# A change to a kernel

A Trainium2 kernel in Tile for eight cores. Each change is traced through the code before it is run; then its result is given, and at the end why.

## The inputs

From the reference program:

~~~python
kernel_name = 'mk_adj_preln_d4_adj_r2_6d8cc0'
~~~

The reference program's inputs, by name, type and shape, before any split over the cores:

~~~text
x: bfloat16 [64, 128, 64]
adj: bfloat16 [64, 128, 128]
L1_gnn_W1: bfloat16 [128, 192]
L1_gnn_b1: bfloat16 [192]
L1_gnn_W2: bfloat16 [192, 64]
L1_gnn_b2: bfloat16 [64]
L2_gnn_gamma: bfloat16 [64]
L2_gnn_beta: bfloat16 [64]
L2_gnn_W: bfloat16 [64, 64]
L2_gnn_b: bfloat16 [64]
L3_gnn_W: bfloat16 [64, 64]
L3_gnn_a: bfloat16 [128, 1]
~~~

## The kernel

This version passes the check below.

~~~python
from concourse import mybir, bass
from concourse.libnrt import PhysicalAddress, get_dma_mask_from_physical, logical_to_physical_core_id
F32 = mybir.dt.float32
BF = mybir.dt.bfloat16
I32 = mybir.dt.int32
OP = mybir.AluOpType
AF = mybir.ActivationFunctionType
X = mybir.AxisListType.X
X_ = X
NG = 8
NP = 4
SHARD = ("core_a", "core_b", "hbm")
ALL = [list(range(8))]
CHUNKS = [
    [(0, 4, 128)],
    [(4, 4, 128)],
    [(8, 4, 128)],
    [(12, 4, 128)],
    [(16, 3, 92), (19, 4, 50)],
    [(23, 12, 16)],
]
POOLED = [(2, 1), (2, 2), (2, 3), (3, 0), (3, 1), (3, 2), (3, 3)]
TAIL = (
    "0A 0L 0K w4 w4 0B 0N 1L 1A 1B 0R 0X 0H 0T_ 1N 0C_ 0Z1 1X 1R 0r1 1H 0Z0 0l1 0m1 1M 1T_ 1K 0W_ 0r0 0l0 0m0 0M w1 "
    "1C_ 0e1 1Z0 1Z1 1r0 1l0 0e0 1r1 0P1 w1 0j1 1m0 1l1 0P0 0j0 1m1 0w 1e0 1e1 0Y0 0Y1 0v 1P0 0y 1j0 1W_ 1P1 0q 1w "
    "1j1 1Y0 0E 1Y1 0o 1v0 1v1 1y0 1E0 1y1 1q0 1q1 1E1 1o0 1o1 "
).split()
def input_shard_spec():
    return {"x": (SHARD, None, None), "adj": (SHARD, None, None)}
def kernel(tc, ins, outs):
    nc = tc.nc
    V, S, G, T = nc.vector, nc.scalar, nc.gpsimd, nc.tensor
    goff = {}
    cw = []
    e = 0
    for ch in CHUNKS:
        c0 = e
        for (s0, ns, n) in ch:
            goff[s0] = e
            e += ns * n
        cw.append((c0, e - c0))
    E = e
    cnt = [sum(ns for ch in CHUNKS for (s0, ns, n) in ch if n > j) for j in range(128)]
    HS = [slice(0, 4), slice(4, 8)]
    with tc.tile_pool(name="c", bufs=1) as C, \
            tc.tile_pool(name="w", bufs=2) as W, \
            tc.tile_pool(name="tp", bufs=4) as TP, \
            tc.tile_pool(name="dr", bufs=1, space=bass.MemoryType.DRAM) as DR, \
            tc.psum_pool(name="pg", bufs=5) as PG, \
            tc.psum_pool(name="ps", bufs=2) as PS, \
            tc.psum_pool(name="pr", bufs=1) as PR:
        early = [True]
        def ps(shape, dt=F32):
            return (PG if early[0] else PS).tile(shape, dt, tag="G", name="ps")
        def mm(out, lhsT, rhs, **kw):
            for q in (slice(0, 64), slice(64, 128)):
                T.matmul(out[q], lhsT=lhsT[:, q], rhs=rhs, **kw)
        def tr(out, in_):
            for q in (slice(0, 64), slice(64, 128)):
                T.transpose(out[q], in_[:, q], ident[:])
        S.preload_act_table_set("natural_log_exp_and_others")
        ones = C.tile([128, 128], BF, name="ones")
        V.memset(ones[:], 1.0)
        c128 = C.tile([128, 128], BF, name="c128")
        V.memset(c128[:], 128.0)
        inv128 = C.tile([128, 128], BF, name="inv128")
        V.memset(inv128[:], 1.0 / 128)
        eps = C.tile([128, 1], F32, name="eps")
        V.memset(eps[:], 1e-5)
        nwu = C.tile([128, 3, 128], BF, name="nwu")
        ident = C.tile([128, 128], BF, name="ident")
        G.affine_select(out=ident[:], in_=ones[:], compare_op=OP.is_equal, fill=0.0, base=0,
                        pattern=[[-1, 128]], channel_multiplier=1)
        pidx = C.tile([128, 1], F32, name="pidx")
        G.iota(pidx[:], pattern=[[0, 1]], base=0, channel_multiplier=1, allow_small_or_imprecise_dtypes=True)
        iota = C.tile([128, 128], BF, name="iota")
        G.iota(iota[:], pattern=[[1, 128]], base=0, channel_multiplier=0, allow_small_or_imprecise_dtypes=True)
        niota = C.tile([128, 128], BF, name="niota")
        tri = C.tile([128, 128], BF, name="tri")
        G.affine_select(out=tri[:], in_=ones[:], compare_op=OP.is_ge, fill=0.0, base=0,
                        pattern=[[1, 128]], channel_multiplier=-1)
        ncnt = C.tile([128, 128], BF, name="ncnt")
        j = 0
        while j < 128:
            k = j
            while k < 128 and cnt[k] == cnt[j]:
                k += 1
            V.memset(ncnt[:, j:k], -float(cnt[j]))
            j = k
        wv = C.tile([128, 512], BF, name="wv")
        V.memset(wv[:], 0.0)
        a_sb = C.tile([128, NG, 128], BF, name="a_sb")
        x0 = C.tile([128, NG, 64], BF, name="x0")
        adj, xin = ins["adj"], ins["x"]
        nc.sync.dma_start(out=a_sb[:, 0:4, :], in_=adj[0:4, :, :].rearrange("g j k -> j g k"))
        nc.sync.dma_start(out=x0[:], in_=xin[:, :, :].rearrange("g j f -> j g f"))
        nc.sync.dma_start(out=a_sb[:, 4:8, :], in_=adj[4:8, :, :].rearrange("g j k -> j g k"))
        w1d = ins["L1_gnn_W1"][:, :].rearrange("(t f) h -> f t h", t=2)
        w1s = C.tile([128, 2, 192], BF, name="w1s")
        nc.scalar.dma_start(out=w1s[0:64], in_=w1d)
        nc.scalar.dma_start(out=w1s[64:128], in_=w1d)
        for hh in range(2):
            nc.sync.dma_start(out=wv[64 * hh:64 * hh + 64, 192 * hh:192 * hh + 192], in_=w1d[:, 1, :])
        cols = C.tile([128, 4], BF, name="cols")
        b1 = ins["L1_gnn_b1"]
        col = lambda ap: ap.rearrange("(p o) -> p o", o=1)
        w2s = C.tile([128, 64], BF, name="w2s")
        w2c = C.tile([128, 2, 64], BF, name="w2c")
        V.memset(w2c[:], 0.0)
        V.memset(nwu[:], 0.0)
        bc = C.tile([128, 5, 64], BF, name="bc")
        wsm = C.tile([128, 2, 64], BF, name="wsm")
        with nc.allow_non_contiguous_dma(reason="parameter columns"):
            nc.sync.dma_start(out=cols[:, 0:1], in_=col(b1[0:128]))
            nc.sync.dma_start(out=w2s[:], in_=ins["L1_gnn_W2"][0:128, :])
            for hh in range(2):
                nc.sync.dma_start(out=w2c[64 * hh:64 * hh + 64, hh, :], in_=ins["L1_gnn_W2"][128:192, :])
            nc.sync.dma_start(out=bc[:, 0, :], in_=ins["L1_gnn_b2"][:].unsqueeze(0).to_broadcast([128, 64]))
            nc.sync.dma_start(out=bc[:, 4, :], in_=b1[128:192].unsqueeze(0).to_broadcast([128, 64]))
            nc.sync.dma_start(out=bc[:, 1, :], in_=ins["L2_gnn_b"][:].unsqueeze(0).to_broadcast([128, 64]))
            nc.sync.dma_start(out=bc[:, 2:4, :], in_=ins["L3_gnn_a"][:, :].rearrange("(t f) o -> o t f", t=2).to_broadcast([128, 2, 64]))
            for hh in range(2):
                q = slice(64 * hh, 64 * hh + 64)
                nc.sync.dma_start(out=cols[q, 2:3], in_=col(ins["L2_gnn_gamma"][:]))
                nc.sync.dma_start(out=cols[q, 3:4], in_=col(ins["L2_gnn_beta"][:]))
                nc.sync.dma_start(out=wsm[q, 0, :], in_=ins["L2_gnn_W"][:, :])
                nc.sync.dma_start(out=wsm[q, 1, :], in_=ins["L3_gnn_W"][:, :])
        wsum = C.tile([128, 192], BF, name="wsum")
        nb1 = C.tile([128, 1], F32, name="nb1")
        w2n = C.tile([128, 64], BF, name="w2n")
        def wsums():
            G.tensor_tensor(wsum[:], w1s[:, 0, :], w1s[:, 1, :], OP.add)
            for hh in range(2):
                q = slice(64 * hh, 64 * hh + 64)
                G.tensor_copy(nwu[q, hh, :], wsum[q, 0:128])
                G.tensor_copy(nwu[q, 2, q], wsum[q, 128:192])
            G.tensor_scalar(nb1[:], cols[:, 0:1], -1.0, None, OP.mult)
            G.tensor_scalar(nb2[:, 0:2, :], bc[:, 4:5, :].to_broadcast([128, 2, 64]), -1.0 / 128, None, OP.mult)
            G.tensor_scalar(nb2[:, 2:4, :], bc[:, 0:1, :].to_broadcast([128, 2, 64]), -1.0 / 128, None, OP.mult)
            G.tensor_scalar(w2n[:], w2s[:], -1.0, None, OP.mult)
        def big(name):
            return C.tile([128, NG, 128], BF, name=name)
        m, at, mt, ct, pt, pm, mtp, rt, mbias, ast, asc = [big(n) for n in
            ("m", "at", "mt", "ct", "pt", "pm", "mtp", "rt", "mbias", "ast", "asc")]
        nemp = C.tile([128, NP, 3, 128], BF, name="nemp")
        ohs = [C.tile([128, 4, E], BF, name="oh%d" % h) for h in range(2)]
        key = C.tile([128, NG], F32, name="key")
        d = C.tile([128, NG], F32, name="d")
        rdeg = C.tile([128, NG], F32, name="rdeg")
        lnd = C.tile([128, NG], F32, name="lnd")
        sd = C.tile([128, NG], F32, name="sd")
        nrd = C.tile([128, NG], F32, name="nrd")
        viol = C.tile([128, 2], F32, name="viol")
        x1 = C.tile([128, NG, 64], F32, name="x1")
        def ln_stages(xt, gs, name, res, idx, eng=None):
            n = gs.stop - gs.start
            s = W.tile([128, n], F32, tag="ln_s%d" % n, name="ln_s")
            nm = W.tile([128, n], F32, tag="ln_m%d" % n, name="ln_m")
            xc = W.tile([128, n, 64], F32, tag="ln_xc%d" % n, name="ln_xc")
            sq = W.tile([128, n, 64], F32, tag="ln_sq%d" % n, name="ln_sq")
            v = W.tile([128, n], F32, tag="ln_v%d" % n, name="ln_v")
            r = W.tile([128, n], F32, tag="ln_r%d" % n, name="ln_r")
            h = W.tile([128, n, 64], BF, tag="ln_h" + name, name="ln_h", bufs=NG // n)
            res[idx] = h
            V.reduce_sum(s[:], xt[:, gs, :], axis=X)
            (eng or V).tensor_scalar(nm[:], s[:], -1.0 / 64, None, OP.mult)
            (eng or V).tensor_tensor(xc[:], xt[:, gs, :], nm[:].unsqueeze(2).to_broadcast([128, n, 64]), OP.add)
            yield
            S.activation(sq[:], xc[:], AF.Square, scale=0.125)
            yield
            V.reduce_sum(v[:], sq[:], axis=X)
            yield
            S.activation(r[:], v[:], AF.Ln, bias=eps[:, 0:1])
            S.activation(r[:], r[:], AF.Exp, scale=-0.5)
            yield
            V.scalar_tensor_tensor(h[:], xc[:], 0.0, r[:].unsqueeze(2).to_broadcast([128, n, 64]), OP.max, OP.mult)
        def ln_bn(xt, gs, n, name, res, idx, eng=None):
            st6 = W.tile([128, n, 6], F32, tag="lb_s%d" % n, name="lb_s")
            mv = W.tile([128, n, 2], F32, tag="lb_m%d" % n, name="lb_m")
            xc = W.tile([128, n, 64], F32, tag="ln_xc%d" % n, name="ln_xc")
            r = W.tile([128, n, 1], F32, tag="lb_r%d" % n, name="lb_r")
            h = W.tile([128, n, 64], BF, tag="ln_h" + name, name="ln_h", bufs=NG // n)
            res[idx] = h
            xs = xt[:, gs, :]
            for i in range(n):
                V.bn_stats(st6[:, i, :], xs[:, i, :])
            for i in range(n):
                V.bn_aggr(mv[:, i, :], st6[:, i, :])
            yield
            S.activation(r[:], mv[:, :, 1:2], AF.Ln, bias=eps[:, 0:1])
            S.activation(r[:], r[:], AF.Exp, scale=-0.5)
            yield
            (eng or V).tensor_tensor(xc[:], xs, mv[:, :, 0:1].to_broadcast([128, n, 64]), OP.subtract)
            yield
            yield
            V.scalar_tensor_tensor(h[:], xc[:], 0.0, r[:].to_broadcast([128, n, 64]), OP.max, OP.mult)
        def ln(xt, gs, name):
            res = [None]
            for _ in ln_stages(xt, gs, name, res, 0):
                pass
            return res[0]
        h0 = [None, None]
        h1 = [None, None]
        pk = [None, None]
        rvs = [None, None]
        wm = [None]
        def warm(*cols):
            if wm[0] is None:
                wm[0] = PR.tile([128, 4, 128], F32, tag="R", name="wm")
            for n in cols:
                mm(wm[0][:, 0:n // 128, :], ones[:], ones[:].unsqueeze(1).to_broadcast([128, n // 128, 128]),
                   start=True, stop=True, skip_group_check=True)
        def s_tr(h):
            p = ps([128, 4, 128], BF)
            for i in range(4):
                tr(p[:, i, :], a_sb[:, 4 * h + i, :])
            yield
            V.tensor_scalar(mt[:, HS[h], :], p[:], 0.0, None, OP.is_gt)
            yield
            S.copy(at[:, HS[h], :], p[:])
        def s_m(h):
            G.tensor_scalar(m[:, HS[h], :], a_sb[:, HS[h], :], 0.0, None, OP.is_gt)
        def s_pre(h):
            pk[h] = ps([128, 4, 128])
            mm(pk[h][:], inv128[:], niota[:].unsqueeze(1).to_broadcast([128, 4, 128]), start=True, stop=False, skip_group_check=True)
        def s_key(h):
            pc = PG.tile([128, 2, 4], F32, tag="G", name="pc")
            for i in range(4):
                mm(pc[:, 0, i:i + 1], mt[:, 4 * h + i, :], c128[:, 0:1], start=True, stop=True)
            mm(pk[h][:], c128[:], mt[:, HS[h], :], start=False, stop=True, skip_group_check=True)
            yield
            V.tensor_scalar(key[:, HS[h]], pc[:, 0, :], pidx[:, 0:1], None, OP.subtract)
        def s_ct(h):
            V.tensor_tensor(ct[:, HS[h], :], pk[h][:], key[:, HS[h]].unsqueeze(2).to_broadcast([128, 4, 128]), OP.is_lt)
        def s_pm(h):
            pc2 = ps([128, 4])
            for i in range(4):
                mm(pc2[:, i:i + 1], ct[:, 4 * h + i, :], ones[:, 0:1], start=True, stop=True)
            yield
            V.tensor_tensor(pm[:, HS[h], :], iota[:].unsqueeze(1).to_broadcast([128, 4, 128]),
                            pc2[:].unsqueeze(2).to_broadcast([128, 4, 128]), OP.is_equal)
        def s_mtp(h):
            p = ps([128, 4, 128])
            for i in range(4):
                mm(p[:, i, :], m[:, 4 * h + i, :], pm[:, 4 * h + i, :], start=True, stop=True)
            yield
            S.copy(mtp[:, HS[h], :], p[:])
        def s_rt(h):
            p = ps([128, 4, 128])
            mm(p[:], tri[:], mtp[:, HS[h], :], start=True, stop=True)
            yield
            V.tensor_tensor(rt[:, HS[h], :], p[:], mtp[:, HS[h], :], OP.mult)
        def struct_c(h):
            hs = HS[h]
            p = ps([128, 4, 128])
            mm(p[:], ones[:], mtp[:, hs, :], start=True, stop=False, skip_group_check=True)
            mm(p[:], inv128[:], ncnt[:].unsqueeze(1).to_broadcast([128, 4, 128]), start=False, stop=True, skip_group_check=True)
            yield
            pv = p[:].rearrange("p (a t) k -> p a t k", t=2)
            S.activation(nemp[:, 2 * h:2 * h + 2, 0:2, :], pv, AF.Relu, scale=-1.0)
            for i in range(2):
                q = slice(64 * i, 64 * i + 64)
                S.activation(nemp[q, 2 * h:2 * h + 2, 2, :], pv[q, :, i, :], AF.Relu, scale=-1.0)
            junk = W.tile([1, 512], BF, name="junkv")
            S.activation(junk[:], p[0:1].rearrange("p a k -> p (a k)"), AF.Relu, accum_out=viol[0:1, h:h + 1])
            yield
            G.tensor_copy(rsum[0:1, h:h + 1], viol[0:1, h:h + 1])
            rvs[h] = G.value_load(rsum[0:1, h:h + 1], min_val=0, max_val=65536)
        def pt_prep(h):
            p = ps([128, 4, 128], BF)
            for i in range(4):
                tr(p[:, i, :], pm[:, 4 * h + i, :])
            yield
            S.copy(pt[:, HS[h], :], p[:])
        def onehot(h, lo, hi, eng=None):
            for ch in CHUNKS:
                for (s0, ns, n) in ch:
                    for i in range(ns):
                        if lo <= s0 + i < hi:
                            o = goff[s0] + i * n
                            (eng or V).tensor_scalar(ohs[h][:, :, o:o + n], rt[:, HS[h], 0:n], float(s0 + i + 1), None, OP.is_equal)
        def lay0d(h):
            hs = HS[h]
            pd = PS.tile([128, 4], F32, tag="G", name="pd")
            for i in range(4):
                mm(pd[:, i:i + 1], at[:, 4 * h + i, :], ones[:, 0:1], start=True, stop=True)
            yield
            V.tensor_scalar(rdeg[:, hs], pd[:], 1.0, None, OP.max)
            V.reciprocal(rdeg[:, hs], rdeg[:, hs])
            S.copy(d[:, hs], pd[:])
        def lay0(h):
            hs = HS[h]
            p = ps([128, 4, 64])
            for i in range(4):
                mm(p[:, i, :], at[:, 4 * h + i, :], h0[h][:, i, :], start=True, stop=True)
            yield
            for i in range(4):
                g = 4 * h + i
                V.scalar_tensor_tensor(x1[:, g, :], p[:, i, :], rdeg[:, g:g + 1], x0[:, g, :], OP.mult, OP.add)
        x2 = C.tile([128, NG, 64], F32, name="x2")
        nvw = C.tile([128, NP, 512], BF, name="nvw")
        nva = nvw[:, :, 0:384].rearrange("p a (t h) -> p a t h", t=2)
        nb2 = C.tile([128, 4, 64], BF, name="nb2")
        nua = C.tile([128, NP, 3, 128], BF, name="nua")
        rsum = C.tile([128, 2], I32, name="rsum")
        dmk = DR.tile([128, 2, 128], BF, name="dmk")
        dnv = DR.tile([128, 2, 192], BF, name="dnv")
        acc = C.tile([128, 3, 128], F32, name="acc")
        resm = C.tile([128, 2, 128], BF, name="resm")
        KB = 16
        fmk = C.tile([128, KB * 256], BF, name="fmk")
        fnb = C.tile([128, 3, KB], BF, name="fnb")
        ft = C.tile([128, KB, 128], F32, name="ft")
        state = {}
        def setup_a_(pr):
            yield from setup_a(pr)
        def setup_b_(pr):
            yield from setup_b(pr)
        def setup_a(pr):
            gp = (2 * pr, 2 * pr + 1)
            hh = h1[pr // 2]
            l0 = (2 * pr) % 4
            pT = ps([128, 128], BF)
            tr(pT[:], hh[:, l0:l0 + 2, :].rearrange("p g f -> p (g f)"))
            pX = ps([128, 128])
            for i in range(2):
                T.matmul(pX[64 * i:64 * i + 64, :], lhsT=hh[:, l0 + i, :], rhs=pm[:, gp[i], :], start=True, stop=True)
            yield
            hT = W.tile([128, 128], BF, name="hT")
            S.copy(hT[:], pT[:])
            xp = W.tile([128, 128], BF, name="xp")
            S.copy(xp[:], pX[:])
            state[pr] = (hT, xp)
        def setup_b(pr):
            hT, xp = state[pr]
            pV = ps([128, 512])
            mm(pV[:], hT[:], wv[:], start=True, stop=False, skip_group_check=True)
            mm(pV[:, 128:192], ones[:], nb2[:, 0, :], start=False, stop=True, skip_group_check=True)
            mm(pV[:, 320:512], ones[:], nb2[:, 1:4, :], start=False, stop=True, skip_group_check=True)
            pU = ps([128, 3, 128])
            for t in range(3):
                mm(pU[:, t, :], nwu[:, t, :], xp[:], start=True, stop=True)
            yield
            S.activation(nvw[:, pr, :], pV[:], AF.Copy, scale=-1.0)
            vw = nvw[:, pr, 384:512].rearrange("p (g o) -> p g o", g=2)
            nu = nua[:, pr]
            S.activation(nu[:, 0:2, :], pU[:, 0:2, :], AF.Identity, bias=nb1[:, 0:1], scale=-1.0)
            S.activation(nu[:, 2, :], pU[:, 2, :], AF.Copy, scale=-1.0)
            state[pr] = (xp, vw)
        def fallback(pr, cr):
            gs = slice(2 * pr, 2 * pr + 2)
            G.tensor_tensor(resm[:], rt[:, gs, :], ncnt[:].unsqueeze(1).to_broadcast([128, 2, 128]), OP.add)
            G.tensor_scalar(resm[:], resm[:], 0.0, None, OP.is_gt)
            G.dma_start(out=dmk[:], in_=resm[:])
            G.dma_start(out=dnv[:], in_=nva[:, pr])
            G.memset(acc[:], 0.0)
            for k0 in range(0, 128, KB):
                G.dma_start(out=fmk[:], in_=dmk[k0:k0 + KB, :, :].rearrange("k g r -> (k g r)").unsqueeze(0).to_broadcast([128, KB * 256]))
                with nc.allow_non_contiguous_dma(reason="fallback columns"):
                    for i in range(2):
                        G.dma_start(out=fnb[:, i, :], in_=dnv[k0:k0 + KB, i, 0:128].rearrange("k h -> h k"))
                        G.dma_start(out=fnb[64 * i:64 * i + 64, 2, :], in_=dnv[k0:k0 + KB, i, 128:192].rearrange("k h -> h k"))
                fm = fmk[:].rearrange("p (k g r) -> p k g r", g=2, r=128)
                for t in range(3):
                    ub = nua[:, pr, t, :].unsqueeze(1).to_broadcast([128, KB, 128])
                    vb = fnb[:, t, :].unsqueeze(2).to_broadcast([128, KB, 128])
                    G.tensor_tensor(ft[:], vb, ub, OP.subtract)
                    G.tensor_scalar(ft[:], ft[:], 0.0, None, OP.max)
                    if t < 2:
                        G.tensor_tensor(ft[:], ft[:], vb, OP.subtract)
                        G.tensor_tensor(ft[:], ft[:], fm[:, :, t, :], OP.mult)
                    else:
                        for i in range(2):
                            q = slice(64 * i, 64 * i + 64)
                            G.tensor_tensor(ft[q], ft[q], fm[q, :, i, :], OP.mult)
                    w = KB
                    while w > 1:
                        w //= 2
                        G.tensor_tensor(ft[:, 0:w, :], ft[:, 0:w, :], ft[:, w:2 * w, :], OP.add)
                    G.tensor_tensor(acc[:, t, :], acc[:, t, :], ft[:, 0, :], OP.add)
            G.tensor_tensor(cr[:], cr[:], acc[:], OP.add)
        def v3(tl, o, k, n):
            return tl[:, o:o + k * n].rearrange("p (s n) -> p s n", s=k)
        def on_pool(pr, ci):
            return (pr, ci) in POOLED
        def gather(pr, ci):
            oh = ohs[pr // 2]
            l0 = (2 * pr) % 4
            nv = nva[:, pr]
            xp = state[pr][0]
            ch, (c0, w) = CHUNKS[ci], cw[ci]
            pgs = []
            for t in range(2):
                pg = PG.tile([128, 512], F32, tag="G", name="pg")
                for i in range(2):
                    T.matmul(pg[64 * i:64 * i + 64, 0:w], lhsT=nv[:, t, 64 * i:64 * i + 64], rhs=oh[:, l0 + t, c0:c0 + w], start=True, stop=True)
                pgs.append(pg)
            pg = PG.tile([128, 512], F32, tag="G", name="pg")
            for i in range(2):
                T.matmul(pg[64 * i:64 * i + 64, 0:w], lhsT=nv[:, i, 128:192], rhs=oh[:, l0 + i, c0:c0 + w], start=True, stop=on_pool(pr, ci), skip_group_check=True)
            for (s0, ns, n) in () if on_pool(pr, ci) else ch:
                o = goff[s0] - c0
                for i in range(2):
                    q = slice(64 * i, 64 * i + 64)
                    T.matmul(v3(pg[q], o, ns, n), lhsT=nwu[:, 2, q],
                             rhs=xp[:, 0:n].unsqueeze(1).to_broadcast([128, ns, n]), start=False, stop=True, skip_group_check=True)
            pgs.append(pg)
            return pgs
        def elementwise(pr, ci, pgs):
            w = cw[ci][1]
            tx, ty, tz = [TP.tile([128, 512], BF, name=n) for n in ("tx", "ty", "tz")]
            if on_pool(pr, ci):
                (s0, ns, n), = CHUNKS[ci]
                S.copy(tz[:, 0:w], pgs[2][:, 0:w])
                S.copy(ty[:, 0:w], pgs[1][:, 0:w])
                G.tensor_tensor(v3(tz, 0, ns, n), v3(tz, 0, ns, n),
                                nua[:, pr, 2, 0:n].unsqueeze(1).to_broadcast([128, ns, n]), OP.subtract)
            else:
                S.copy(ty[:, 0:w], pgs[1][:, 0:w])
                S.activation(tz[:, 0:w], pgs[2][:, 0:w], AF.Relu)
            vmin(pr, ci, 0, pgs[0], tx)
            return tx, ty, tz
        def vmin(pr, ci, t, src, dst):
            ch, (c0, w) = CHUNKS[ci], cw[ci]
            for (s0, ns, n) in ch:
                o = goff[s0] - c0
                V.tensor_tensor(v3(dst, o, ns, n), v3(src, o, ns, n),
                                nua[:, pr, t, 0:n].unsqueeze(1).to_broadcast([128, ns, n]), OP.min)
        def reduce_(pr, ci, tiles):
            tx, ty, tz = tiles
            if ci == 0:
                Rst[pr] = PR.tile([128, 144], F32, tag="R", name="R")
                first[:] = [True, True]
            R = Rst[pr]
            def red(i, lhsT, rhs, ns, n, stop=False):
                q = slice(64 * i, 64 * i + 64)
                o = R[q, 0:n] if ns == 1 else R[q, :].rearrange("p (s n) -> p s n", n=n)[:, 0::8, :]
                T.matmul(o, lhsT=lhsT, rhs=rhs if ns == 2 else rhs.rearrange("p s n -> p (s n)"), start=first[i], stop=stop,
                         skip_group_check=True)
                first[i] = False
            bl = []
            for (s0, ns, n) in CHUNKS[ci]:
                o = goff[s0] - cw[ci][0]
                st_ = 2 if n == 16 else 1
                for b in range(0, ns, st_):
                    bl.append((o + b * n, st_, n))
            for (o, k, n) in bl:
                red(0, w2n[:], v3(tx, o, k, n), k, n)
                red(1, w2n[:], v3(ty, o, k, n), k, n)
            for (o, k, n) in bl:
                for i in range(2):
                    red(i, w2c[:, i, :], v3(tz, o, k, n), k, n)
            if ci == len(CHUNKS) - 1:
                cr, vw = state[pr][2], state[pr][1]
                for i in range(2):
                    red(i, vw[:, i, :], mtp[:, 2 * pr + i, :].unsqueeze(1), 1, 128)
                for i in range(2):
                    red(i, w2s[:], cr[:, i, :].unsqueeze(1), 1, 128)
                for i in range(2):
                    red(i, w2c[:, i, :], cr[:, 2, :].unsqueeze(1), 1, 128, stop=True)
        def corr(pr):
            cr = W.tile([128, 3, 128], BF, name="cr")
            V.scalar_tensor_tensor(cr[:], nua[:, pr], 0.0, nemp[:, pr], OP.min, OP.mult)
            state[pr] = state[pr] + (cr,)
        def excess(h):
            with tc.If(rvs[h] > 0):
                for pr in (2 * h, 2 * h + 1):
                    fallback(pr, state[pr][2])
        h2 = [None] * NP
        hst = C.tile([128, NG, 64], BF, name="hst")
        Rst = {}
        first = [True, True]
        rs_t = [C.tile([128, 192], BF, name="Rs%d" % i) for i in range(2)]
        for t in rs_t:
            V.memset(t[:, 144:192], 0.0)
        def finish(pr):
            gp = (2 * pr, 2 * pr + 1)
            gs = slice(2 * pr, 2 * pr + 2)
            Rs = rs_t[pr % 2]
            S.copy(Rs[:, 0:144], Rst[pr][:])
            yield
            pO = ps([128, 128])
            mm(pO[:], Rs[:, 0:128], ident[:], start=True, stop=False, skip_group_check=True)
            T.matmul(pO[0:64, :], lhsT=Rs[:, 128:192], rhs=ident[:], start=False, stop=True, skip_group_check=True)
            yield
            op_ = W.tile([128, 2, 64], BF, name="op")
            S.copy(op_[:], pO[:].rearrange("p (g o) -> p g o", g=2))
            yield
            pF = ps([128, 2, 64])
            for i in range(2):
                mm(pF[:, i, :], pt[:, gp[i], :], op_[:, i, :], start=True, stop=True)
            yield
            V.tensor_tensor(x2[:, gs, :], pF[:], x1[:, gs, :], OP.add)
            yield from ln_bn(x2, gs, 2, "2", h2, pr)
            yield
            if pr == 3:
                V.tensor_tensor(hst[:, gs, :], h2[pr][:], h2[pr][:], OP.mult)
            else:
                S.square(hst[:, gs, :], h2[pr][:])
        def wprep():
            pw = ps([128, 64], BF)
            T.transpose(pw[:], w1s[0:64, 1, 0:128], ident[0:64, 0:64])
            w1t = C.tile([128, 64], BF, name="w1t")
            S.copy(w1t[:], pw[:])
            pw = ps([128, 64])
            for hh in range(2):
                T.matmul(pw[64 * hh:64 * hh + 64, :], lhsT=w1t[:], rhs=w2s[:], start=True, stop=True)
            for hh in range(2):
                q = slice(64 * hh, 64 * hh + 64)
                S.copy(wv[q, 384 + 64 * hh:448 + 64 * hh], pw[q, :])
        gb = C.tile([128, 2], F32, name="gb")
        wl2 = C.tile([128, 2, 64], BF, name="wl2")
        wl3 = C.tile([128, 2, 64], BF, name="wl3")
        s1b = C.tile([128, 2, 128], BF, name="s1b")
        s2b = C.tile([128, 2, 128], BF, name="s2b")
        wa = C.tile([128, 2], F32, name="wa")
        junk = C.tile([128, 2, 64], F32, name="junk")
        def late_a():
            G.tensor_copy(gb[:], cols[:, 2:4])
            for t in range(2):
                G.tensor_tensor(junk[:, t, :], wsm[:, 1, :], bc[:, 2 + t, :], OP.mult)
            for t in (wl2, wl3, s1b, s2b):
                G.memset(t[:], 0.0)
            for hh in range(2):
                q = slice(64 * hh, 64 * hh + 64)
                G.tensor_copy(wl2[q, hh, :], wsm[q, 0, :])
                G.tensor_copy(wl3[q, hh, :], wsm[q, 1, :])
        def late_b():
            V.reduce_sum(wa[:], junk[:], axis=X)
            for hh in range(2):
                q = slice(64 * hh, 64 * hh + 64)
                V.tensor_scalar(s1b[q, hh, :], ones[q, :], wa[q, 0:1], None, OP.mult)
                V.tensor_scalar(s2b[q, hh, :], ones[q, :], wa[q, 1:2], None, OP.mult)
        def dnorm():
            S.activation(lnd[:], d[:], AF.Ln)
            S.activation(sd[:], lnd[:], AF.Exp, scale=0.5)
            S.activation(nrd[:], lnd[:], AF.Exp, scale=-0.5)
            G.tensor_scalar(sd[:], sd[:], -1.0, None, OP.mult)
        def mb_prep():
            V.tensor_scalar(mbias[:], m[:], 1.0, 9e15, OP.subtract, OP.mult)
        def asc_prep(h):
            G.tensor_tensor(asc[:, HS[h], :], a_sb[:, HS[h], :], sd[:, HS[h]].unsqueeze(2).to_broadcast([128, 4, 128]), OP.mult)
        def ast_prep(h):
            p = ps([128, 4, 128], BF)
            for i in range(4):
                tr(p[:, i, :], asc[:, 4 * h + i, :])
            yield
            V.tensor_tensor(ast[:, HS[h], :], p[:], nrd[:, HS[h]].unsqueeze(2).to_broadcast([128, 4, 128]), OP.mult)
        wg = C.tile([128, 2, 64], BF, name="wg")
        shb = C.tile([64, 128], BF, name="shb")
        cb = C.tile([128, 64], BF, name="cb")
        sbc = C.tile([128, NP, 128], F32, name="sbc")
        po_, qt_, pst_ = [], [], []
        def half64(g):
            return slice(64 * (g % 2), 64 * (g % 2) + 64)
        def l2_w():
            G.tensor_scalar(wg[:], wl2[:], gb[:, 0:1], None, OP.mult)
            G.tensor_scalar(shb[:], ones[0:64, :], gb[0:64, 1:2], None, OP.mult)
        def l2_cb():
            pcb = PG.tile([128, 64], F32, tag="G", name="pcb")
            T.matmul(pcb[:], lhsT=shb[:], rhs=wsm[0:64, 0, :], start=True, stop=True)
            yield
            V.tensor_tensor(cb[:], pcb[:], bc[:, 1, :], OP.add)
        def l2_sum():
            psb = PG.tile([128, NP, 128], F32, tag="G", name="psb")
            for g in range(NG):
                T.matmul(psb[half64(g), g // 2, :], lhsT=ones[:, 0:64], rhs=ast[:, g, :], start=True, stop=True)
            yield
            V.tensor_scalar(sbc[:], psb[:], 1.0, None, OP.add)
        def l2_po():
            for t, o in ((0, 0), (1, 1), (2, 0)):
                po_.append(PG.tile([128, NP, 64], F32, tag="G", name="po%d" % t))
                for p in range(4):
                    mm(po_[t][:, p, :], ast[:, 4 * o + p, :], cb[:], start=(p == 0), stop=False, skip_group_check=True)
                    mm(po_[t][:, p, :], ident[:], cb[:], start=False, stop=False, skip_group_check=True)
        def l2_qt(pairs):
            if not qt_:
                qt_.append(PG.tile([128, NP, 128], F32, tag="G", name="qt"))
            for p in pairs:
                for g in (2 * p, 2 * p + 1):
                    T.matmul(qt_[0][half64(g), p, :], lhsT=h2[p][:, g % 2, :], rhs=ast[:, g, :], start=True, stop=False, skip_group_check=True)
                    T.matmul(qt_[0][half64(g), p, :], lhsT=h2[p][:, g % 2, :], rhs=ident[:], start=False, stop=True, skip_group_check=True)
        def l2_st(pairs, sq):
            if not pst_:
                pst_.append(PR.tile([1, 128], F32, tag="R", name="pst"))
            for p in pairs:
                for i in range(2):
                    src = hst[:, 2 * p + i, :] if sq else h2[p][:, i, :]
                    T.matmul(pst_[0][:, 64 * sq:64 * sq + 64], lhsT=ones[:, 0:1], rhs=src,
                             start=(p == 0 and i == 0 and not sq), stop=(p == 3 and i == 1), skip_group_check=True)
        EN = mybir.EngineType
        def run(g):
            for _ in g or ():
                pass
        with tc.manual_schedule(engines={EN.DVE, EN.Activation, EN.PE, EN.Pool}):
            V.tensor_scalar(niota[:], iota[:], -1.0, None, OP.mult)
            s_m(0)
            l0a = ln_bn(x0, HS[0], 4, "0", h0, 0, G)
            l0b = ln_bn(x0, HS[1], 4, "0", h0, 1)
            l1a = ln_bn(x1, HS[0], 4, "1", h1, 0)
            l1b = ln_bn(x1, HS[1], 4, "1", h1, 1)
            A = lambda g: (lambda: next(g, None))
            s_pre(0)
            warm(256)
            run(s_tr(0))
            warm(512, 384)
            next(l0a)
            next(l0a)
            next(l0a)
            s_m(1)
            wsums()
            k0 = s_key(0)
            ld = lay0d(0)
            next(k0)
            next(ld)
            warm(512, 512, 512)
            run(k0)
            s_ct(0)
            run(l0a)
            la = lay0(0)
            next(la)
            sp = s_pm(0)
            next(sp)
            warm(512, 512, 512)
            run(ld)
            run(sp)
            run(la)
            run(s_mtp(0))
            next(l1a)
            warm(512, 512)
            srt = s_rt(0)
            next(srt)
            next(l1a)
            wprep()
            next(l1a)
            run(l1a)
            run(srt)
            onehot(0, 16, 35, G)
            run(setup_a(0))
            onehot(0, 0, 6)
            sb = setup_b(0)
            next(sb)
            st1 = s_tr(1)
            next(st1)
            s_pre(1)
            run(sb)
            onehot(0, 6, 10)
            k1 = s_key(1)
            early[0] = False
            pre = {k: [] for k in range(60)}
            mid = {k: [] for k in range(60)}
            post = {k: [] for k in range(60)}
            oh = lambda h, lo, hi, eng=None: (lambda: onehot(h, lo, hi, eng))
            def pe2(k, g):
                post[k].append(A(g))
                pre[k + 1].append(A(g))
            pre[0] += [A(st1)]
            post[0] += [oh(0, 10, 12)]
            pe2(0, setup_a_(1))
            pre[1] += [A(l0b)]
            post[1] += [A(st1), A(k1), oh(0, 12, 14)]
            pre[2] += [A(k1), A(l0b)]
            post[2] += [oh(0, 14, 16), A(l0b), late_a]
            sc0 = struct_c(0)
            pe2(2, sc0)
            pre[3] += [lambda: s_ct(1)]
            post[3] += [lambda: run(l0b), A(sc0)]
            pe2(3, setup_b_(1))
            pe2(4, s_pm(1))
            pe2(4, lay0d(1))
            pe2(5, s_mtp(1))
            pe2(5, lay0(1))
            post[4] += [lambda: corr(0), lambda: corr(1), lambda: excess(0)]
            pe2(6, s_rt(1))
            pe2(6, pt_prep(0))
            post[6] += [A(l1b)]
            post[7] += [A(l1b), A(l1b), oh(1, 16, 35, G)]
            post[8] += [lambda: run(l1b), oh(1, 0, 3)]
            pe2(9, setup_a_(2))
            post[9] += [oh(1, 3, 6)]
            pe2(10, setup_b_(2))
            post[10] += [oh(1, 6, 9)]
            sc1 = struct_c(1)
            pe2(7, sc1)
            post[11] += [oh(1, 9, 11)]
            pe2(17, pt_prep(1))
            post[8] += [A(sc1)]
            post[12] += [oh(1, 11, 14)]
            post[13] += [oh(1, 14, 16)]
            pe2(13, setup_a_(3))
            pe2(14, setup_b_(3))
            post[14] += [dnorm]
            post[15] += [lambda: asc_prep(0)]
            post[16] += [lambda: asc_prep(1), lambda: excess(1)]
            post[14] += [lambda: corr(2)]
            post[15] += [lambda: corr(3)]
            post[22] += [l2_w]
            post[25] += [late_b, mb_prep]
            pe2(18, ast_prep(0))
            pe2(19, ast_prep(1))
            for p, (k1_, k2_, k3_) in enumerate(((7, 8, 11), (13, 15, 16), (19, 20, 21), (25, 26, 27))):
                f = A(finish(p))
                post[k1_].insert(0, f)
                post[k2_] += [f]
                pre[k2_ + 1] += [f]
                post[k3_] += [f]
                pre[k3_ + 1] += [f]
                for i in range(5):
                    post[k3_ + 2 + i] += [f]
            pe2(25, l2_sum())
            pe2(25, l2_cb())
            post[26] += [lambda: l2_qt((0, 1))]
            post[27] += [lambda: l2_qt((2,)), lambda: [l2_st((0, 1, 2), sq) for sq in range(2)], l2_po]
            post[34] += [lambda: l2_st((3,), 0), lambda: l2_st((3,), 1), lambda: l2_qt((3,))]
            ew = {}
            for k in range(36):
                if k < 24:
                    pgs = gather(*divmod(k, 6))
                if 2 <= k < 26:
                    reduce_(*divmod(k - 2, 6), ew.pop(k - 2))
                for f in pre[k]:
                    f()
                if k < 24:
                    ew[k] = elementwise(*divmod(k, 6), pgs)
                if 1 <= k < 25:
                    vmin(*divmod(k - 1, 6), 1, ew[k - 1][1], ew[k - 1][1])
                    if on_pool(*divmod(k - 1, 6)):
                        V.tensor_scalar(ew[k - 1][2][:], ew[k - 1][2][:], 0.0, None, OP.max)
                for f in post[k]:
                    f()
        early[0] = True
        st = C.tile([1, 128], F32, name="st")
        V.tensor_copy(st[:], pst_[0][:])
        qt = qt_[0]
        sta = C.tile([8, 128], F32, name="sta")
        every = [nc.dram_tensor("every%d" % h, [8, 4, 128, 64], BF) for h in range(2)]
        xo = [C.tile([128, 4, 64], BF, name="xo%d" % h) for h in range(2)]
        one8 = C.tile([8, 1], F32, name="one8")
        V.memset(one8[:], 1.0 / 8192)
        x3 = C.tile([128, NG, 64], F32, name="x3")
        x3m = C.tile([128, NG, 64], F32, name="x3m")
        wh = [C.tile([128, 4, 65], BF, name="wh%d" % h) for h in range(2)]
        for h in range(2):
            G.memset(wh[h][:, :, 64:65], 1.0)
        bst = C.tile([128, 2], F32, name="bst")
        br = C.tile([128, 1], F32, name="br")
        wsc = C.tile([128, 2, 64], BF, name="wsc")
        qn = C.tile([128, NP, 128], BF, name="qn")
        out = outs[0]
        pid = nc.sync.partition_id()
        with tc.collective(replica_groups=ALL, shared_outs=[sta[:], every[0][:, :, :, :], every[1][:, :, :, :]], sems=3) as cc:
            inc = cc.remote_dma_broadcast_einops(sta[:], st[:], remote_sem=cc.sems[0], repeat="R p f -> S (R p) f")
            cc.wait_inc(cc.sems[0], inc, acquire=[sta[:]])
            h3 = [None, None]
            def half(h):
                hs = HS[h]
                lr = W.tile([128, 4, 64], F32, name="lr")
                pZ, R_ = [], {}
                PQ = [slice(0, 2), slice(2, 4)]
                ops = {}
                def op(f):
                    ops[f.__name__] = f
                def op2(f):
                    for p in range(2):
                        ops[f.__name__ + str(p)] = lambda p=p: f(p)
                @op
                def K():
                    for p in range(2):
                        pz = ps([128, 2, 128])
                        T.matmul(pz[:], lhsT=ident[:], rhs=mbias[:, hs, :][:, PQ[p], :], start=True, stop=False, skip_group_check=True)
                        pZ.append(pz)
                @op
                def L():
                    S.activation(lr[:], po_[1 if h else 2][:], AF.Relu, scale=0.99)
                @op
                def A():
                    if h == 0:
                        V.scalar_tensor_tensor(x3[:, hs, :], po_[h][:], 0.01, x2[:, hs, :], OP.mult, OP.add)
                    else:
                        G.tensor_tensor(lr[:], lr[:], x2[:, hs, :], OP.add)
                @op
                def B():
                    if h == 0:
                        V.tensor_tensor(x3[:, hs, :], x3[:, hs, :], lr[:], OP.add)
                    else:
                        V.scalar_tensor_tensor(x3[:, hs, :], po_[h][:], 0.01, lr[:], OP.mult, OP.add)
                @op
                def M():
                    G.tensor_tensor(x3m[:, hs, :], x3[:, hs, :], ones[:, 0:64].unsqueeze(1).to_broadcast([128, 4, 64]), OP.subtract)
                gl = ln_bn(x3, hs, 4, "3", h3, h)
                @op
                def N():
                    next(gl)
                @op
                def R():
                    next(gl)
                @op
                def X():
                    next(gl)
                    next(gl)
                @op
                def H():
                    next(gl, None)
                hT = W.tile([128, 2, 128], BF, name="hT3")
                lz = W.tile([128, 4, 128], F32, name="lz")
                r8 = W.tile([128, 4, 128], F32, name="r8")
                nmx = W.tile([128, 4], F32, name="nmx")
                pe = W.tile([128, 4, 128], BF, name="pe")
                pj = W.tile([128, 4, 128], BF, name="pj")
                ri = W.tile([128, 4, 1], F32, name="ri")
                y = W.tile([128, 4, 64], F32, name="y")
                ey = W.tile([128, 4, 64], F32, name="ey")
                yp = W.tile([128, 4, 64], F32, name="yp")
                @op
                def T_():
                    R_["T"] = PS.tile([128, 2, 128], BF, tag="G", name="pT3")
                    for p in range(2):
                        T.transpose(R_["T"][:, p, :], h3[h][:, PQ[p], :], ident[:])
                @op
                def C_():
                    S.copy(hT[:], R_["T"][:])
                @op2
                def Z(p):
                    T.matmul(pZ[p][:], lhsT=hT[:, p, :], rhs=s1b[:], start=False, stop=False, skip_group_check=True)
                    for i in range(2):
                        T.matmul(pZ[p][:, i, :], lhsT=s2b[:, i, :], rhs=hT[:, p, :], start=False, stop=True, skip_group_check=True)
                @op
                def W_():
                    R_["W"] = PS.tile([128, 2, 2, 64], F32, tag="G", name="pW")
                    for p in range(2):
                        T.matmul(R_["W"][:, p], lhsT=hT[:, p, :], rhs=wl3[:], start=True, stop=True)
                @op2
                def r(p):
                    S.activation(r8[:, PQ[p], :], pZ[p][:], AF.Relu, scale=0.8)
                @op
                def w():
                    S.copy(wh[h][:, :, 0:64], R_["W"][:].rearrange("p a b f -> p (a b) f"))
                @op2
                def l(p):
                    V.scalar_tensor_tensor(lz[:, PQ[p], :], pZ[p][:], 0.2, r8[:, PQ[p], :], OP.mult, OP.add)
                @op2
                def m(p):
                    V.tensor_reduce(nmx[:, PQ[p]], lz[:, PQ[p], :], axis=X_, op=OP.max, negate=True)
                @op2
                def e(p):
                    for i in (2 * p, 2 * p + 1):
                        S.activation(pe[:, i, :], lz[:, i, :], AF.Exp, bias=nmx[:, i:i + 1])
                @op2
                def P(p):
                    if "P" not in R_:
                        R_["P"] = ps([128, 4, 128], BF)
                    for i in (2 * p, 2 * p + 1):
                        T.transpose(R_["P"][:, i, :], pe[:, i, :], ident[:])
                @op2
                def j(p):
                    V.tensor_copy(pj[:, PQ[p], :], R_["P"][:, PQ[p], :])
                @op2
                def Y(p):
                    if "Y" not in R_:
                        R_["Y"] = ps([128, 4, 65])
                    for i in (2 * p, 2 * p + 1):
                        T.matmul(R_["Y"][:, i, :], lhsT=pj[:, i, :], rhs=wh[h][:, i, :], start=True, stop=True)
                def fin(tag, q):
                    n = q.stop - q.start
                    def v():
                        V.reciprocal(ri[:, q, :], R_["Y"][:, q, 64:65])
                    def y_():
                        V.tensor_tensor(y[:, q, :], R_["Y"][:, q, 0:64], ri[:, q, :].to_broadcast([128, n, 64]), OP.mult)
                    def E_():
                        S.activation(ey[:, q, :], y[:, q, :], AF.Exp)
                    def q_():
                        V.scalar_tensor_tensor(yp[:, q, :], y[:, q, :], 0.0, x3m[:, hs, :][:, q, :], OP.max, OP.add)
                    def o():
                        V.scalar_tensor_tensor(xo[h][:, q, :], ey[:, q, :], 1.0, yp[:, q, :], OP.min, OP.add)
                    for name, f in (("v", v), ("y", y_), ("E", E_), ("q", q_), ("o", o)):
                        ops[name + tag] = f
                if h == 0:
                    fin("", slice(0, 4))
                else:
                    for p in range(2):
                        fin(str(p), PQ[p])
                return ops
            def send(h):
                sem = cc.sems[1 + h]
                for arm in tc.SwitchCoreId([mybir.EngineType.Pool]):
                    r = arm.logical % 8
                    first_ = arm.logical - r
                    mask = lambda k: get_dma_mask_from_physical(
                        logical_to_physical_core_id(first_ + k, arm.node_id_4), logical_to_physical_core_id(first_, arm.node_id_4))
                    if r == 0:
                        cc.wait_inc(sem, sum(bin(mask(k)).count("1") for k in range(1, 8)), acquire=[every[h][:, :, :, :]])
                    else:
                        pa = PhysicalAddress.from_phys(logical_to_physical_core_id(first_, arm.node_id_4), node_id=arm.node_id_4)
                        cc.remote_dma(every[h][r].rearrange("g j f -> j g f"), xo[h][:], remote_sem=sem,
                                      pid=pa.pnc, routing_id=pa.rid, dma_engine_mask=mask(r))
            with tc.manual_schedule(engines={EN.DVE, EN.Activation, EN.PE, EN.Pool}):
                wm[0] = None
                warm(512, 512, 512)
                pb = PS.tile([128, 2], F32, tag="G", name="pb")
                for k in range(2):
                    for hh in range(2):
                        T.matmul(pb[64 * hh:64 * hh + 64, k:k + 1], lhsT=sta[:, 64 * k:64 * k + 64], rhs=one8[:],
                                 start=True, stop=True, skip_group_check=True)
                warm(512, 512, 512, 512)
                V.tensor_copy(bst[:], pb[:])
                V.scalar_tensor_tensor(br[:], bst[:, 0:1], bst[:, 0:1], bst[:, 1:2], OP.mult, OP.subtract)
                S.activation(br[:], br[:], AF.Ln, bias=eps[:, 0:1], scale=-1.0)
                S.activation(br[:], br[:], AF.Exp, scale=-0.5)
                for o in range(2):
                    pp = slice(2 * o, 2 * o + 2)
                    V.scalar_tensor_tensor(qn[:, pp, :], sbc[:, pp, :], bst[:, 0:1], qt[:, pp, :], OP.mult, OP.subtract)
                    if o == 0:
                        V.tensor_scalar(wsc[:], wg[:], br[:, 0:1], -1.0, OP.mult, OP.mult)
                    for t in (1,) if o else (0, 2):
                        for p in range(2):
                            T.matmul(po_[t][:, 2 * p:2 * p + 2, :], lhsT=qn[:, 2 * o + p, :], rhs=wsc[:], start=False, stop=True, skip_group_check=True)
                ops = [half(0), half(1)]
                for t in TAIL:
                    if t[0] == "w":
                        warm(*[512] * int(t[1:]))
                    else:
                        ops[int(t[0])].pop(t[1:])()
                assert not ops[0] and not ops[1]
                for h in range(2):
                    send(h)
                for h in range(2):
                    nc.scalar.dma_start(out=out[4 * h:4 * h + 4, :, :].rearrange("g j f -> j g f"), in_=xo[h][:])
                with tc.If(pid == 0):
                    for h in range(2):
                        nc.sync.dma_start(out=out[:, :, :].rearrange("(r two g) (c j) f -> two r (g c) (j f)", r=8, two=2, c=8)[h][1:8],
                                          in_=every[h][1:8].rearrange("r g (c j) f -> r (g c) (j f)", c=8))
~~~

## The check

Each version is built for the chip and then run in the instruction-level simulator with its race detector on. The run must end, and the outputs must be finite and agree with the reference within bounds. A version can fail by a data race, a semaphore race, a deadlock, NaN or inf, wrong values, a read of memory that it has not written, or a refusal by the build. The simulator fills memory that was never written with NaN and refuses most reads of bytes that still belong to an earlier tile. Tile gives a tile its slot at its first write; tiles of one tag take their slots in the order in which the code first writes them, while other ready work may be reordered; a deadlock over slots is found when the kernel is built.

## Change 1, to the kernel above

~~~diff
--- before.py
+++ after.py
@@ -16,8 +16,8 @@
     [(4, 4, 128)],
     [(8, 4, 128)],
     [(12, 4, 128)],
-    [(16, 3, 92), (19, 4, 50)],
-    [(23, 12, 16)],
+    [(16, 3, 60), (19, 4, 24)],
+    [(23, 12, 8)],
 ]
 POOLED = [(2, 1), (2, 2), (2, 3), (3, 0), (3, 1), (3, 2), (3, 3)]
 TAIL = (
~~~

### Trace

1. The diff has one hunk, in `CHUNKS`. The fifth chunk becomes `(16, 3, 60), (19, 4, 24)` in place of widths 92 and 50. The sixth becomes `(23, 12, 8)` in place of width 16. Touched through it are `goff`, `cw`, `E`, `cnt`, `ncnt`, the `ohs` shape, the `gather` and `vmin` widths, and the block list in `reduce_`, which addresses the PSUM tile `R` (tag "R", pool `PR`, `bufs=1`).

2. Offsets. Chunks 0 to 3 give 4·4·128 = 2048 columns. Chunk 4 is now 180 + 96 = 276 wide, with `goff[16]` = 2048 and `goff[19]` = 2228. Chunk 5 is 96 wide, with `goff[23]` = 2324, so `E` = 2420. Previously `E` was 2048 + 476 + 192 = 2716. `ohs` shrinks, and every slice stays inside it because `onehot` uses the same `goff` and `n`. All widths are at most 512, so `pg[..., 0:w]` fits a bank. Space and bounds hold here.

3. Do the counts still describe the covered slots? `cnt[j]` sums `ns` for `n > j`: 35 for j below 8, 23 for 8 to 23, 19 for 24 to 59, 16 from 60 on. `ncnt` is filled from this, and `struct_c` computes the excess as Relu of degree minus count. Anything beyond the narrower slots goes to `fallback`, whose mask is `rt + ncnt > 0`. The guard `rvs[h] > 0` is computed at run time. The greatest sum is 4·128·112 = 57344, below `max_val=65536`. So narrower slots shift edges into the fallback path, and by itself that loses no values.

4. Is `fallback` fed in time? `excess(0)` sits in `post[4]`; `setup_b_(1)` finishes in `pre[4]` and `corr(0)`, `corr(1)` come just before it. `cr`, `nva` and `nua` for both pairs are written by then. `fmk` is [128, 4096] and takes 16·256 elements; `fnb` has all three rows written, row 2 by two partition halves. Tile places the semaphores for these DMAs. No fault appears there.

5. Pooled pairs: `POOLED` names only chunks 1, 2 and 3, each with a single (s0, ns, n) entry of full width 512. The unpack `(s0, ns, n), = CHUNKS[ci]` and the Relu over the whole `tz` tile are untouched.

6. Now `reduce_`. The block step is `st_ = 2 if n == 16 else 1`. With the old last chunk, n was 16, so blocks were pairs and the output was `R[q, :].rearrange("p (s n) -> p s n", n=n)[:, 0::8, :]`. `R` has 144 columns, 9 groups of 16; groups 0 and 8 are columns 0:16 and 128:144. That was the only write reaching 128:144.

7. With n = 8 the test fails, so `st_` = 1 and chunk 5 produces twelve blocks with ns = 1. Each writes `R[q, 0:n]`, which is columns 0:8. The sums into 0:8 are correct. Chunk 0 blocks write 0:128, chunk 4 writes 0:60 and 0:24. The closing matmuls with `vw`, `w2s` and `w2c` pass ns = 1, n = 128, so they write 0:128. Who writes 128:144 now? No printed line does.

8. Could the first matmul with `start=first[i]` cover it? The Trainium skill's PSUM page says that such a matmul clears the written-bits over the bank and quadrants, not the data, and bytes that it does not write keep their old data. So columns 128:144 remain unwritten by this tile.

9. Is it read? `finish` starts with `S.copy(Rs[:, 0:144], Rst[pr][:])`, all 144 columns. For pair 0, chunk 5 is reduced at k = 7 and `post[7]` runs this copy first. The slot's previous owner is `wm`, [128, 4, 128], whose `warm(512, ...)` calls wrote the whole bank. Columns 128:144 of the first `R` therefore still hold the bytes of `wm`. Later pairs would inherit columns from the same single slot.

10. Does any line make that read harmless? `V.memset(t[:, 144:192], 0.0)` clears only `Rs` from column 144 on. The next matmul uses `lhsT=Rs[:, 128:192]` and adds the stale columns into `pO`, so they also reach the output. No line closes it.

11. Weighing: offsets, counts, fallback and pooled work hold. The copy in `finish(0)` reads 16 columns of `R` which the tile never wrote and which belong to `wm`, on every schedule and whether or not the fallback runs. Wrong sums would follow only if that read were let through. The forecast is a failure by reading unwritten bytes or another tile's bytes.

Verdict before the run: it reads memory that it has not written, or goes out of bounds (chance of passing: 3 in 100).

### Result

The version read memory that it had not written, or went out of bounds.

~~~text
concourse.bass_interp.WorkerFailure: Worker process crashed during simulation: 1 (exit code 1), 2 (exit code 1), 3 (exit code 1), 4 (exit code 1), 5 (exit code 1), 6 (exit code 1), 7 (exit code 1), 8 (exit code 1)
Worker 1 raised RuntimeError: Attempt to read data for psum tensor R_536 (id: 30) accessed memory that's potentially conflicting with
- wm_233 (line 209, id: 2)
(The other workers' errors are in this exception's `raised`, and on stderr.)
~~~

## Trying a fix

Steps 6 to 9 found this fault: `R_536` is the tile `R` and `wm_233` the earlier owner of its slot. A repair has to keep chunk 5 paired at n = 8 and make the tile, the copy and the zeroed tail of `Rs` meet at column 136.

~~~diff
--- before.py
+++ after.py
@@ -430,10 +430,10 @@
             tx, ty, tz = tiles
             if ci == 0:
-                Rst[pr] = PR.tile([128, 144], F32, tag="R", name="R")
+                Rst[pr] = PR.tile([128, 136], F32, tag="R", name="R")
                 first[:] = [True, True]
             R = Rst[pr]
             def red(i, lhsT, rhs, ns, n, stop=False):
                 q = slice(64 * i, 64 * i + 64)
-                o = R[q, 0:n] if ns == 1 else R[q, :].rearrange("p (s n) -> p s n", n=n)[:, 0::8, :]
+                o = R[q, 0:n] if ns == 1 else R[q, :].rearrange("p (s n) -> p s n", n=n)[:, 0::16, :]
                 T.matmul(o, lhsT=lhsT, rhs=rhs if ns == 2 else rhs.rearrange("p s n -> p (s n)"), start=first[i], stop=stop,
                          skip_group_check=True)
@@ -442,5 +442,5 @@
             for (s0, ns, n) in CHUNKS[ci]:
                 o = goff[s0] - cw[ci][0]
-                st_ = 2 if n == 16 else 1
+                st_ = 2 if n == 8 else 1
                 for b in range(0, ns, st_):
                     bl.append((o + b * n, st_, n))
@@ -473,10 +473,10 @@
         rs_t = [C.tile([128, 192], BF, name="Rs%d" % i) for i in range(2)]
         for t in rs_t:
-            V.memset(t[:, 144:192], 0.0)
+            V.memset(t[:, 136:192], 0.0)
         def finish(pr):
             gp = (2 * pr, 2 * pr + 1)
             gs = slice(2 * pr, 2 * pr + 2)
             Rs = rs_t[pr % 2]
-            S.copy(Rs[:, 0:144], Rst[pr][:])
+            S.copy(Rs[:, 0:136], Rst[pr][:])
             yield
             pO = ps([128, 128])
~~~

`R` has 17 groups of 8, and the step of 16 picks groups 0 and 16, columns 0:8 and 128:136. Chunk 0 writes 0:128, so all 136 copied columns are written, and columns 136:192 of `Rs` are zero. The second matmul in `finish` still folds column 128 + k onto row k. The remaining risk is the fallback, which narrower slots make likelier to run: a hidden race there, or its bfloat16 `cr`, could fail. Its indices and signs agree, so a pass is likely. Chance of passing: 80 in 100.

The patched version passed the check.

The run confirms that the rebuilt pairing passes the check; the patched version was not run on a chip. It cures the fault: columns 128:136 again hold real sums, and no ordering was added. All the change's widths stay, so nothing of it is given up. "A repair has to keep chunk 5 paired" is too strong: by step 7 the unpaired sums into 0:8 are correct, so ending `R` and the copy at column 128 and zeroing `Rs` from there would also remove the read (not run). The five edits were run only together. The test `n == 8`, the step 16 and the literal 136 still tie `reduce_` and `finish` to one width and must move with `CHUNKS`. The pass does not show that `fallback` ran.

## Why change 1 failed

The rule that decides is the stated check's: most reads, this plain copy among them, may not meet bytes that still belong to an earlier tile, whatever is done with them later. What protected the copy before was the width 16 of the last chunk. It met the test `n == 16`, and 8·16 + 16 = 144 made its second group end where `R` and the copy end.

A chip would be harmed (not run). The leftover values, 128 each from ones times ones, would pass through `Rs[:, 128:192]` into rows 0 to 15 of `pO`, since the memset of `Rs` begins at column 144.

The trace in hindsight. Steps 6 to 9 decided it, and the run of the patched version agrees with them.

Step 3 is false in "The greatest sum is 4·128·112 = 57344": the counts differ by column, so full degree gives 4·(8·93 + 16·105 + 36·109 + 68·112) = 55856, still below 65536. Step 5 is false in "`POOLED` names only chunks 1, 2 and 3": `(3, 0)` puts chunk 0 there too, also one entry of width 512. Step 10 is loose in "The next matmul": after the copy, `mm(pO[:], Rs[:, 0:128], ...)` comes first, and the matmul with `Rs[:, 128:192]` follows it; the conclusion stands.

The patched version keeps the widths 60, 24 and 8, so the narrower slots themselves pass the check once the pairing follows them. No second fault appeared.

To carry over. When a chunk width changes, look for code that tests that exact width, as `n == 16` does here, and check that the accumulator columns read afterwards are all still written.
